# A change to a kernel

A Trainium2 kernel in raw Bass. Each change is traced through the code before it is run; then its result is given, and at the end why.

## The inputs

The reference program's inputs, by name, type and shape:

~~~text
x: float32 [8, 128, 512]
ctx_4096: float32 [8, 128, 512]
mask_1x1xSxS2_ff0: float32 [1, 1, 128, 128]
L0_xattn_Wq: float32 [512, 512]
L0_xattn_Wk: float32 [512, 128]
L0_xattn_Wv: float32 [512, 128]
L0_xattn_Wo: float32 [512, 512]
L0_ffn_W_base: float32 [512, 512]
L0_ffn_b_base: float32 [512]
L0_ffn_W_router: float32 [8, 512]
L0_ffn_A_stack: float32 [8, 16, 512]
L0_ffn_B_stack: float32 [8, 512, 16]
L1_xattn_Wq: float32 [512, 512]
L1_xattn_bq: float32 [512]
L1_xattn_Wk: float32 [512, 512]
L1_xattn_bk: float32 [512]
L1_xattn_Wv: float32 [512, 512]
L1_xattn_bv: float32 [512]
L1_xattn_interference: float32 [16, 4, 4]
L1_xattn_amp: float32 [1]
L1_xattn_Wo: float32 [512, 512]
L1_xattn_bo: float32 [512]
L1_ffn_W_base: float32 [512, 512]
L1_ffn_b_base: float32 [512]
L1_ffn_W_router: float32 [8, 512]
L1_ffn_b_router: float32 [8]
L1_ffn_lora_A: float32 [8, 512, 16]
L1_ffn_lora_B: float32 [8, 16, 512]
L2_ffn_w1: int32 [5504, 64]
L2_ffn_s1: float32 [11008]
L2_ffn_w2: int32 [5504, 64]
L2_ffn_s2: float32 [11008]
L2_ffn_w3: int32 [5504, 64]
L2_ffn_s3: float32 [11008]
L3_xattn_q_proj_w: float32 [4096, 512]
L3_xattn_k_proj_w: float32 [1024, 512]
L3_xattn_v_proj_w: float32 [1024, 512]
L3_xattn_o_proj_w: float32 [512, 4096]
L3_xattn_q_norm_w: float32 [128]
L3_xattn_k_norm_w: float32 [128]
L3_ffn_route_w: float32 [8, 512]
L3_ffn_A: float32 [8, 16, 512]
L3_ffn_Bw: float32 [8, 512, 16]
~~~

## The kernel

This version passes the check below. Parts that the changes do not touch are left out, as marked.

~~~python
from contextlib import ExitStack
import numpy as np
import concourse.bass as bass
from concourse import mybir
from concourse.alu_op_type import AluOpType as ALU
ACT = mybir.ActivationFunctionType
AX = mybir.AxisListType
F32 = mybir.dt.float32
F32R = mybir.dt.float32r
F16 = mybir.dt.float16
BF16 = mybir.dt.bfloat16
I32 = mybir.dt.int32
U32 = mybir.dt.uint32
P = 128
B = 8
D = 512
KC = D // P
TOK = B * P
HALF = TOK // 2
HB = B // 2
EPS = 1e-5
# ... lines 22 to 28 left out
def split_passes(nc, out, stationary, moving, first, last):
    for n, (s, m) in enumerate(PASSES):
        ins = nc.tensor.matmul(out, stationary[s], moving[m], start=first and n == 0, stop=last and n == 2)
    return ins
def fp(ap):
    return ap.bitcast(F32)
def load_inputs(nc, c, d):
    with ExitStack() as ctx:
        raw = ctx.enter_context(nc.sbuf_tensor("ctx_raw", [P, KC, TOK], F32))
        loaded = c.sem("in_loaded")
        ctx_loaded = c.sem("ctx_loaded")
        high = c.sem("ctx_high")
# ... lines 41 to 70 left out
    n.stats_done, n.mv_done, n.var_ready = c.sem(t + "stats_done"), c.sem(t + "mv_done"), c.sem(t + "var_ready")
# ... lines 72 to 92 left out
def norm_transpose(nc, c, d, t, xnT, bias=None):
# ... lines 94 to 161 left out
def small_head_attention(nc, c, d, layer, xnT):
# ... lines 163 to 168 left out
    SCALE = (8 if own_kv else 16) ** -0.5
    N = B * SG
    t = f"a{layer}_"
    with ExitStack() as ctx:
        def sb(name, shape, dt=F32):
            return ctx.enter_context(nc.sbuf_tensor(t + name, shape, dt))
        def pair(name, shape, dt=F32R):
            return sb(name + "_hi", shape, dt), sb(name + "_lo", shape, dt)
        def sem(name):
            return c.sem(t + name)
        kTm = pair("kTm", [P, MASKS, TOK])
        qT = pair("qT", [P, 4 if own_kv else 1, TOK])
        wq, wk, wv, wo = pair("wq", [P, KC, P]), pair("wk", [P, KC, P]), pair("wv", [P, KC, P]), pair("wo", [P, D])
# ... lines 182 to 195 left out
        prob = sb("prob", [P, 2, HALF])
        pT = pair("pT", [P, 2, HALF], F16)
        o_raw, o_inv, o_sb = sb("o_raw", [P, 2, P]), sb("o_inv", [P, 2, HEADS]), sb("o_sb", [P, 2, P])
        oT = pair("oT", [P, 2, P])
        once_loaded = sem("once_loaded")
# ... lines 201 to 208 left out
        m_full = sem("m_full")
        m_high = sem("m_high")
        m_free = sem("m_free")
# ... lines 212 to 215 left out
        s_free = sem("s_free")
        p_ready = sem("p_ready")
# ... lines 218 to 223 left out
        S, PT, OB, M = c.bank[0:2], c.bank[2:4], c.bank[4:6], c.bank[6:8]
# ... lines 225 to 227 left out
        order = (["fq", "fk", "fv", "fb"] if own_kv else []) + ["q0", "q1"] + (["k0", "k1", "v0", "v1"] if own_kv else [])
# ... lines 229 to 231 left out
        by_act = [x for x in order if x[0] != "o" and x != "fb"]
        assert len(ahead) % 2 == 0 and len(order) % 2 == 0
        def tile(g, name):
            return ahead.index(name) if name in ahead else g * len(order) + (len(ahead) + order.index(name))
        def high(g, name):
            return ahead.index(name) if name in ahead else g * len(by_act) + (len(ahead) + by_act.index(name))
        def bank_of(name):
            return M[(ahead.index(name) if name in ahead else order.index(name)) % 2]
# ... lines 240 to 270 left out
            def split(raw, parts, highs, done):
                one = c.ones[:, 0:1].broadcast_to([P, raw.shape[1]]) if raw.ndim == 2 else \
                    c.ones[:, 0:1].unsqueeze(2).broadcast_to([P, raw.shape[1], raw.shape[2]])
                nc.gpsimd.tensor_tensor(parts[0], raw, one, ALU.mult).then_inc(split_high, 1)
                pool.wait_ge(split_high, highs + 1)
                nc.gpsimd.tensor_tensor(parts[1], raw, fp(parts[0]), ALU.subtract).then_inc(done, 1)
# ... lines 277 to 315 left out
            def take(g, name):
                pe.wait_ge(m_free, tile(g, name) + 1)
                return bank_of(name)
            def transposed(g, name, w, rhs, half):
                bank = take(g, name)
                for k in range(KC):
                    ins = split_passes(nc, bank[:, :], [x[:, k, :] for x in w],
                                       [x[:, k, half * HALF:(half + 1) * HALF] for x in rhs], k == 0, k == KC - 1)
                ins.then_inc(m_full, 1)
# ... lines 325 to 478 left out
        def _(dve):
# ... lines 480 to 492 left out
            def values(g, half):
                dve.wait_ge(m_high, high(g, f"v{half}") + 1)
                for u in range(HB):
# ... lines 496 to 498 left out
                    if own_kv:
                        src = src.rearrange("p (h e m) -> p h m e", h=4, m=4)
                        first = first.rearrange("p (h m) e -> p h m e", h=4)
# ... lines 502 to 520 left out
            with dve.Fori(0, KC) as g:
# ... lines 522 to 540 left out
                else:
                    for half in range(2):
                        dve.wait_ge(m_high, high(g, f"q{half}") + 1)
                        cols = slice(half * HALF, (half + 1) * HALF)
                        nc.vector.tensor_tensor(qT[1][:, 0, cols], bank_of(f"q{half}")[:, :], fp(qT[0][:, 0, cols]),
                                                ALU.subtract).then_inc(m_free, 1)
                for n in range(N + 5):
# ... lines 548 to 558 left out
                    if ends(n - 2) is not None:
# ... lines 560 to 562 left out
                        sums = OB[r][:, 0:HEADS * VW].rearrange("p (h w) -> p h w", w=VW)
# ... lines 564 to 567 left out
                        if own_kv:
                            out = o_sb[:, r, :].rearrange("p (h e m) -> p h m e", h=4, m=4)
                            raw = o_raw[:, r, :].rearrange("p (h m e) -> p h m e", h=4, m=4)
                            inv = o_inv[:, r, :].rearrange("p (h m) -> p h m", h=4).unsqueeze(3).broadcast_to([P, 4, 4, DV])
                        else:
                            out = o_sb[:, r, :].rearrange("p (h e) -> p h e", h=HEADS)
                            raw = o_raw[:, r, :].rearrange("p (h e) -> p h e", h=HEADS)
                            inv = o_inv[:, r, :].unsqueeze(2).broadcast_to([P, HEADS, DV])
# ... lines 576 to 588 left out
class Chain:
    def __init__(self, eng, sem, base):
        self.eng, self.sem, self.base, self.n = eng, sem, base, 0
    def __call__(self, ins):
        ins.then_inc(self.sem, 1)
        self.n += 1
        self.eng.wait_ge(self.sem, self.base + self.n)
def moe_ffn(nc, c, d, layer):
    W = HB
    base = layer != 3
# ... lines 599 to 601 left out
    with ExitStack() as ctx:
        def sb(name, shape, dt=F32):
            return ctx.enter_context(nc.sbuf_tensor(t + name, shape, dt))
        def pair(name, shape, dt=F32R):
            return sb(name + "_hi", shape, dt), sb(name + "_lo", shape, dt)
        def sem(name):
            return c.sem(t + name)
        n = layernorm_steps(nc, c, t, ctx, W)
        xnT = pair("xnT", [P, W, KC, P])
# ... lines 611 to 613 left out
        if base:
            w0_raw, w0 = sb("w0_raw", [P, KC, D]), pair("w0", [P, KC, D])
# ... lines 616 to 620 left out
        index, index_f = sb("index", [P, W, EXPERTS], U32), sb("index_f", [P, W, EXPERTS])
# ... lines 622 to 633 left out
        gap_ready, exp_ready = sem("gap_ready"), sem("exp_ready")
# ... lines 635 to 702 left out
        def _(dve):
# ... lines 704 to 713 left out
            with dve.Fori(0, B // W) as it:
# ... lines 715 to 720 left out
                for u in range(W):
                    dve.wait_ge(h_full, it * W + (u + 1))
                    if layer == 1:
                        ins = nc.vector.tensor_tensor(logits[:, u, :], c.bank[u][:, LR:NA], router_bias[:, :], ALU.add)
# ... lines 725 to 762 left out
                for u in range(W):
                    ins = nc.vector.tensor_tensor(hs[:, u, :].rearrange("p (e r) -> p e r", e=EXPERTS),
# ... lines 765 to 777 left out
def context_attention(nc, c, d):
    W = HB
    t = "a2_"
    with ExitStack() as ctx:
        def sb(name, shape, dt=F32):
            return ctx.enter_context(nc.sbuf_tensor(t + name, shape, dt))
        def pair(name, shape, dt=F32R):
            return sb(name + "_hi", shape, dt), sb(name + "_lo", shape, dt)
        def sem(name):
            return c.sem(t + name)
        n = layernorm_steps(nc, c, t, ctx, W)
        xnT = pair("xnT", [P, W, KC, P])
        raw = sb("raw", [P, W, D])
        cx = pair("cx", [P, W, D])
        minus_max, sums, inv = sb("minus_max", [P, W]), sb("sums", [P, W]), sb("inv", [P, W])
        prob = sb("prob", [P, W, P])
# ... lines 794 to 796 left out
        s_full, max_ready, p_ready, inv_ready = sem("s_full"), sem("max_ready"), sem("p_ready"), sem("inv_ready")
# ... lines 798 to 876 left out
def gated_ffn(nc, c, d, xnT):
    t = "f2_"
    with ExitStack() as ctx:
        def sb(name, shape, dt=F32):
            return ctx.enter_context(nc.sbuf_tensor(t + name, shape, dt))
        def pair(name, shape, dt=F32R):
            return sb(name + "_hi", shape, dt), sb(name + "_lo", shape, dt)
        def sem(name):
            return c.sem(t + name)
# ... lines 886 to 926 left out
        def _(pool):
            def scale(ch):
                pool.wait_ge(scales_loaded, ch * 96 + 96)
                for w in range(3):
                    pool.wait_ge(as_float, ch * 3 + (w + 1))
                    nc.gpsimd.tensor_tensor(weight[:, w, :], weight[:, w, :], scales[:, w, :], ALU.mult).then_inc(weight_ready, 1)
            def low(ch):
                for w in range(3):
# ... lines 935 to 938 left out
                    nc.gpsimd.tensor_tensor(parts[w][1][:, :], weight[:, w, :], fp(parts[w][0][:, :]),
                                            ALU.subtract).then_inc(w_low if w < 2 else w2_low, 1)
# ... lines 941 to 944 left out
        def _(pe):
            def chunk(ch):
                pe.wait_ge(w_low, ch * 2 + 2)
                for half in range(2):
                    pe.wait_ge(hidden_ready, ch * 2 + (half + 1))
                    for w in range(2):
                        for k in range(KC):
                            ins = split_passes(nc, UP[2 * half + w][:, :], [x[:, k * P:(k + 1) * P] for x in parts[w]],
                                               [x[:, k, half * HALF:(half + 1) * HALF] for x in xnT], k == 0, k == KC - 1)
                        ins.then_inc(up_full, 1)
                pe.wait_ge(w2_low, ch + 1)
                for b in range(B):
                    if b % HB == 0:
                        pe.wait_ge(h_low, ch * 2 + (b // HB + 1))
                    pe.wait_ge(added, ch * B + (b + 1))
                    split_passes(nc, OUT[b % 4][:, :], [x[:, b * P:(b + 1) * P] for x in hT], [x[:, :] for x in parts[2]],
                                 True, True).then_inc(out_full, 1)
            with pe.Fori(0, HCH) as ch:
                chunk(ch)
        @block.scalar
        def _(act):
            def high(ch, w):
                act.wait_ge(weight_ready, ch * 3 + (w + 1))
                nc.scalar.copy(parts[w][0][:, :], weight[:, w, :]).then_inc(w_high if w < 2 else w2_high, 1)
            def to_float(ch):
                for w in range(3):
                    act.wait_ge(unpacked, ch * 3 + (w + 1))
                    nc.scalar.copy(weight[:, w, :], packed[:, w, :]).then_inc(as_float, 1)
            def chunk(ch, more):
                if more:
# ... lines 975 to 977 left out
                for half in range(2):
# ... lines 979 to 981 left out
                    nc.scalar.copy(hT[0][:, half * HALF:(half + 1) * HALF], hidden[:, half, :]).then_inc(h_high, 1)
                if more:
                    act.wait_ge(up_full, ch * 4 + 4)
                    high(ch + 1, 0)
                    high(ch + 1, 1)
                    act.wait_ge(out_full, ch * B + B)
                    high(ch + 1, 2)
            to_float(0)
            high(0, 0)
            high(0, 1)
            high(0, 2)
            with act.Fori(0, LAST) as ch:
# ... lines 994 to 996 left out
        def _(dve):
            def unpack(ch):
                dve.wait_ge(packed_loaded, ch * 16 + 16)
                for w in range(3):
                    by = shifts[:, 0:1].broadcast_to([P, D]) if w < 2 else shifts[:, 1:1 + D]
# ... lines 1002 to 1005 left out
            def chunk(ch, more):
                if more:
                    unpack(ch + 1)
                for half in range(2):
                    dve.wait_ge(up_full, ch * 4 + (2 * half + 2))
                    dve.wait_ge(gate_ready, ch * 2 + (half + 1))
                    nc.vector.tensor_tensor(hidden[:, half, :], UP[2 * half + 1][:, :], gate[:, half, :], ALU.mult).then_inc(hidden_ready, 1)
                    dve.wait_ge(h_high, ch * 2 + (half + 1))
                    cols = slice(half * HALF, (half + 1) * HALF)
                    nc.vector.tensor_tensor(hT[1][:, cols], hidden[:, half, :], fp(hT[0][:, cols]), ALU.subtract).then_inc(h_low, 1)
                for b in range(B):
                    dve.wait_ge(out_full, ch * B + (b + 1))
                    nc.vector.tensor_tensor(c.x[:, b, :], OUT[b % 4][:, :], c.x[:, b, :], ALU.add).then_inc(added, 1)
            dve.sem_inc(hidden_ready, 2)
            dve.sem_inc(added, 4)
            dve.wait_ge(shifts_loaded, 16)
            unpack(0)
# ... lines 1023 to 1034 stand in the diff
        def pair(name, shape, dt=F32R):
            return sb(name + "_hi", shape, dt), sb(name + "_lo", shape, dt)
# ... lines 1037 to 1051 stand in the diff
        minus_max, sums, inv = sb("minus_max", [P, 3, H]), sb("sums", [P, 3, H]), sb("inv", [P, 3, H])
        prob = sb("prob", [P, 3, H, P])
        pT = pair("pT", [P, HALF])
        oT = pair("oT", [P, H, P])
        once_loaded = sem("once_loaded")
# ... lines 1057 to 1090 stand in the diff
            sp.dma_start(norms[:, :], d["L3_norms"]).then_inc(once_loaded, 16)
            sp.dma_start(mask[:, :], d["mask"]).then_inc(once_loaded, 16)
            def load(g, name, width):
                sp.dma_start(raw[:, 0:width], d[name][bass.ds(g, 1)].rearrange("a p n -> (a p) n")).then_inc(raw_loaded, 16)
            load(0, "L3_wkv", 2 * D)
            sp.wait_ge(raw_split, 1)
            load(0, "L3_wq", 4 * D)
            sp.wait_ge(raw_split, 2)
            load(0, "L3_wo", 4 * D)
            with sp.Fori(1, G) as g:
                sp.wait_ge(raw_split, g * 3)
                load(g, "L3_wkv", 2 * D)
                sp.wait_ge(raw_split, g * 3 + 1)
                load(g, "L3_wq", 4 * D)
                sp.wait_ge(raw_split, g * 3 + 2)
# ... lines 1106 to 1196 stand in the diff
                        ins.then_inc(s_full, 1)
                    if 0 <= n - 4 < N:
# ... lines 1199 to 1208 stand in the diff
                        pe.wait_ge(pT_low, g * N + (b + 1))
                        split_passes(nc, OB[b % 2][:, :], [x[:, b, :] for x in v], [x[:, :] for x in pT], True, True).then_inc(o_full, 1)
                    if 0 <= n - 2 < N:
                        b = n - 2
                        pe.wait_ge(p_ready, g * N + (b + 1))
# ... lines 1214 to 1245 stand in the diff
                            ins = nc.scalar.activation(prob[:, n % 3, h, :], prob[:, n % 3, h, :], ACT.Exp,
                                                       bias=minus_max[:, n % 3, h:h + 1], accum_out=sums[:, n % 3, h:h + 1])
                        ins.then_inc(exp_ready, 1)
                    if 0 <= n - 2 < N:
                        b = n - 2
                        act.wait_ge(pT_full, g * N + (b + 1))
                        nc.scalar.copy(pT[0][:, :], PT[b % 2][:, :]).then_inc(pT_high, 1)
                    if 0 <= n - 3 < N:
# ... lines 1254 to 1324 stand in the diff
                        nc.vector.tensor_tensor(pT[1][:, :], PT[b % 2][:, :], fp(pT[0][:, :]), ALU.subtract).then_inc(pT_low, 1)
                    if 0 <= n - 3 < N:
                        b = n - 3
                        dve.wait_ge(o_high, g * N + (b + 1))
                        nc.vector.tensor_tensor(oT[1][:, :, :], OB[b % 2][:, :].rearrange("p (h t) -> p h t", h=H),
# ... lines 1330 to 1337 stand in the diff
        in_use = []
        def new_semaphore(name):
            in_use.append(nc.alloc_semaphore(name))
            return in_use[-1]
        def clear_semaphores():
            nc.clear_and_free_semaphores(in_use)
            in_use.clear()
            nc.all_engine_barrier()
        c.sem = new_semaphore
        c.x = ctx.enter_context(nc.sbuf_tensor("x", [P, B, D], F32))
        c.ctxT = [ctx.enter_context(nc.sbuf_tensor(f"ctxT_{n}", [P, KC, TOK], F32R)) for n in ("hi", "lo")]
        c.consts = ctx.enter_context(nc.sbuf_tensor("consts_sb", [P, CONSTS], F32))
        c.ones = ctx.enter_context(nc.sbuf_tensor("ones", [P, P], F32))
        c.scratch = ctx.enter_context(nc.sbuf_tensor("scratch", [P, 1], F32))
        c.minus_half = ctx.enter_context(nc.sbuf_tensor("minus_half", [P, 40], F32))
        c.ident = c.consts[:, IDENT:IDENT + P]
        c.bank = [ctx.enter_context(nc.psum_tensor(f"bank{n}", [P, HALF], F32)) for n in range(8)]
        load_inputs(nc, c, d)
        def with_xnT(t, body, bias=None):
            with ExitStack() as inner:
                xnT = [inner.enter_context(nc.sbuf_tensor(f"{t}_{n}", [P, KC, TOK], F32R)) for n in ("xnT_hi", "xnT_lo")]
                norm_transpose(nc, c, d, t + "_", xnT, bias)
                body(xnT)
        steps = [
            lambda: with_xnT("n0", lambda xnT: small_head_attention(nc, c, d, 0, xnT)),
            lambda: moe_ffn(nc, c, d, 0),
            lambda: with_xnT("n1", lambda xnT: small_head_attention(nc, c, d, 1, xnT), "L1_bo"),
            lambda: moe_ffn(nc, c, d, 1),
            lambda: context_attention(nc, c, d),
            lambda: with_xnT("n2", lambda xnT: gated_ffn(nc, c, d, xnT)),
            lambda: with_xnT("n3", lambda xnT: wide_head_attention(nc, c, d, xnT)),
            lambda: moe_ffn(nc, c, d, 3),
        ]
        for n, step in enumerate(steps):
# ... lines 1372 to 1375 left out
def layouts(a):
# ... lines 1377 to 1381 left out
    o["ctxT"] = rows(ctx.transpose(2, 0, 1).reshape(D, TOK))
# ... lines 1383 to 1391 left out
    inter = np.broadcast_to(f["L1_xattn_interference"].reshape(KC, 4, 1, 4, 4), (KC, 4, 8, 4, 4))
    o["L1_inter"] = inter.reshape(KC, P, 4).transpose(1, 0, 2)
    o["L1_amp"] = np.broadcast_to(f["L1_xattn_amp"].reshape(1, 1), (P, 1))
# ... lines 1395 to 1423 left out
    wq = f["L3_xattn_q_proj_w"].reshape(8, 4 * P, KC, P).transpose(0, 3, 2, 1)
    o["L3_wq"] = wq.reshape(8, P, 4 * D)
    wkv = [f[f"L3_xattn_{n}_proj_w"].reshape(8, P, KC, P).transpose(0, 3, 2, 1).reshape(8, P, D) for n in "kv"]
# ... lines 1427 to 1440 left out
~~~

## The check

Each version is built for the chip and then run in the instruction-level simulator with its race detector on. The run must end, and the outputs must be finite and agree with the reference within bounds. A version can fail by a data race, a semaphore race, a deadlock, NaN or inf, wrong values, a read of memory that it has not written, or a refusal by the build. The simulator fills memory that was never written with NaN and refuses most reads of bytes that still belong to an earlier tile. The race detector takes semaphore waits and drains, with what follows from them, as order. Queue order serves between TensorE's matmuls and transposes, except in the row-tile case below; on another engine it does not order a compute instruction's write after an earlier compute instruction's read, whatever the distance. It also counts as data races, when nothing orders them, two engines on one PSUM bank and 32-partition quadrant, reads included; two matmuls from different row tiles of one tiling mode into one bank and quadrant; and two Pool instructions in which different Q7 cores both read or both write the same 16 partitions, the cores being counted from each operand's start partition. A wait on an engine's compute instruction covers its earlier compute instructions. Most reads of SBUF or PSUM bytes last written under another tensor's name are refused, padding included.

## Change 1, to the kernel above

~~~diff
--- before.py
+++ after.py
@@ -1023,12 +1023,44 @@
             with dve.Fori(0, LAST) as ch:
                 chunk(ch, True)
             chunk(LAST, False)
+class Place:
+    def __init__(self, base, names):
+        self.base, self.names = base, names
+    def __call__(self, name):
+        return self.base + self.names.index(name)
 def wide_head_attention(nc, c, d, xnT):
     G, H = 8, 4
     t = "a3_"
-    SCALE = P ** -0.5
     N = B
-    LAGS = 5
+    TICKS = N + 5
+    LATE = {0: ["q10"], 1: ["q11"], 2: ["q12", "s10"], 3: ["q13", "s11"]}
+    EARLY = {8: ["k0", "k1"], 9: ["sk0", "v0", "sk1", "v1"], 10: ["q00", "w0", "q01"],
+             11: ["r0", "q02", "s00"], 12: ["r1", "q03", "w1", "s01"]}
+    early = [x for n in sorted(EARLY) for x in EARLY[n]]
+    body = []
+    for n in range(TICKS):
+        body += [f"o{n - 4}"] if 0 <= n - 4 < N else []
+        body += LATE.get(n, []) + EARLY.get(n, [])
+    assert len(early) % 2 == 0 and len(body) % 2 == 0
+    def by_act(names):
+        return [x for x in names if x[0] in "kqw"]
+    def squares(names):
+        return [x for x in names if x[0] in "kq"]
+    class Where:
+        def __init__(self, g):
+            first = g is None
+            names = early if first else body
+            def base(f):
+                return 0 if first else g * len(f(body)) + len(f(early))
+            self.tile = Place(base(list), names)
+            self.high = Place(base(by_act), by_act(names))
+            self.square = Place(base(squares), squares(names))
+            self.names = names
+        def bank(self, name):
+            return M[self.names.index(name) % 2]
+        def ring(self, name):
+            return squares(self.names).index(name) % 2
+    M = c.bank[6:8]
     with ExitStack() as ctx:
         def sb(name, shape, dt=F32):
             return ctx.enter_context(nc.sbuf_tensor(t + name, shape, dt))
@@ -1037,15 +1069,15 @@
         def sem(name):
             return c.sem(t + name)
         raw = sb("raw", [P, 4 * D])
-        wq, wo = pair("wq", [P, KC, H * P]), pair("wo", [P, H, D])
-        wkv = pair("wkv", [P, 2 * KC, P])
+        wq, wo = pair("wq", [P, KC * H * P]), pair("wo", [P, H * D])
+        wkv = pair("wkv", [P, 2 * KC * P])
         norms = sb("norms", [P, 2])
         mask = sb("mask", [P, P])
         square = sb("square", [P, 2, HALF])
         qT = pair("qT", [P, H, TOK])
         kT = pair("kT", [P, TOK])
         v = pair("v", [P, B, P])
-        held = sb("held", [P, TOK])
+        held_k, held_v = sb("held_k", [P, TOK]), sb("held_v", [P, TOK])
         diag = sb("diag", [P, HB, P])
         var_q, rq = sb("var_q", [P, B, H]), sb("rq", [P, B, H])
         var_k, rk = sb("var_k", [P, B]), sb("rk", [P, B])
@@ -1057,34 +1089,21 @@
         raw_loaded = sem("raw_loaded")
         raw_high = sem("raw_high")
         raw_split = sem("raw_split")
-        m_full, m_high = sem("m_full"), sem("m_high")
+        m_full = sem("m_full")
+        m_high = sem("m_high")
         m_free = sem("m_free")
-        ss_done = sem("ss_done")
-        var_ready = sem("var_ready")
-        rms_ready = sem("rms_ready")
-        rq_ready, diag_ready = sem("rq_ready"), sem("diag_ready")
-        k_high, k_low = sem("k_high"), sem("k_low")
+        k_summed, q_summed = sem("k_summed"), sem("q_summed")
+        var_k_ready, var_q_ready = sem("var_k_ready"), sem("var_q_ready")
+        rk_ready, rq_ready = sem("rk_ready"), sem("rq_ready")
+        diag_ready = sem("diag_ready")
+        k_normed, k_high, k_low = sem("k_normed"), sem("k_high"), sem("k_low")
         s_full = sem("s_full")
         s_free = sem("s_free")
         max_ready, exp_ready, inv_ready = sem("max_ready"), sem("exp_ready"), sem("inv_ready")
         p_ready = sem("p_ready")
         pT_full, pT_high, pT_low = sem("pT_full"), sem("pT_high"), sem("pT_low")
         o_full, o_high, o_low = sem("o_full"), sem("o_high"), sem("o_low")
-        S, PT, OB, M = c.bank[0:2], c.bank[2:4], c.bank[4:6], c.bank[6:8]
-        order = ["v0", "v1", "w0", "w1", "k0", "k1"] + [f"q{h}{a}" for h in range(2) for a in range(H)] + ["r0", "r1"]
-        order += [f"o{b}" for b in range(B)]
-        by_act = [x for x in order if x[0] in "wkq"]
-        squares = [x for x in order if x[0] in "kq"]
-        USES = 2 + N
-        assert len(order) % 2 == 0 and len(squares) % 2 == 0
-        def tile(g, name):
-            return g * len(order) + order.index(name)
-        def high(g, name):
-            return g * len(by_act) + by_act.index(name)
-        def squared(g, name):
-            return g * len(squares) + squares.index(name)
-        def bank_of(name):
-            return M[order.index(name) % 2]
+        S, PT, OB = c.bank[0:2], c.bank[2:4], c.bank[4:6]
         block = ctx.enter_context(nc.Block())
         @block.sync
         def _(sp):
@@ -1106,91 +1125,110 @@
                 load(g, "L3_wo", 4 * D)
         @block.gpsimd
         def _(pool):
-            def split(g, n, w, width):
-                pool.wait_ge(raw_loaded, g * 48 + (n * 16 + 16))
-                nc.gpsimd.tensor_tensor(w[0], raw[:, 0:width], c.ones[:, 0:1].broadcast_to([P, width]), ALU.mult).then_inc(raw_high, 1)
-                pool.wait_ge(raw_high, g * 3 + (n + 1))
-                nc.gpsimd.tensor_tensor(w[1], raw[:, 0:width], fp(w[0]), ALU.subtract).then_inc(raw_split, 1)
-            def flat(w):
-                return [x[:, :, :].rearrange("p a n -> p (a n)") for x in w]
-            def split_kv_q(g):
-                split(g, 0, flat(wkv), 2 * D)
-                split(g, 1, flat(wq), 4 * D)
-            def group(g):
-                split(g, 2, flat(wo), 4 * D)
-                pool.wait_ge(var_ready, g * 2 + 1)
-                nc.gpsimd.tensor_tensor(rk[:, :], var_k[:, :], c.minus_half[:, 0:B], ALU.pow).then_inc(rms_ready, 1)
-                pool.wait_ge(var_ready, g * 2 + 2)
-                nc.gpsimd.tensor_tensor(rq[:, :, :].rearrange("p b h -> p (b h)"), var_q[:, :, :].rearrange("p b h -> p (b h)"),
-                                        c.minus_half[:, 0:B * H], ALU.pow).then_inc(rms_ready, 1)
-                for b in range(B):
-                    pool.wait_ge(inv_ready, g * N + (b + 1))
-                    pool.wait_ge(exp_ready, g * N + (b + 1))
-                    nc.gpsimd.tensor_tensor(prob[:, b % 3, :, :], prob[:, b % 3, :, :],
-                                            inv[:, b % 3, :].unsqueeze(2).broadcast_to([P, H, P]), ALU.mult).then_inc(p_ready, 1)
-            split_kv_q(0)
-            group(0)
-            with pool.Fori(1, G) as g:
-                pool.wait_ge(m_free, tile(g - 1, f"o{B - 1}") + 3)
-                split_kv_q(g)
-                group(g)
+            def split(g, slab, piece):
+                w, first, pieces = ((wkv, 0, 2), (wq, 2, 4), (wo, 6, 4))[slab]
+                cols = slice(piece * D, (piece + 1) * D)
+                if piece == 0:
+                    pool.wait_ge(raw_loaded, g * 48 + (slab * 16 + 16))
+                nc.gpsimd.tensor_tensor(w[0][:, cols], raw[:, cols], c.ones[:, 0:1].broadcast_to([P, D]), ALU.mult).then_inc(raw_high, 1)
+                pool.wait_ge(raw_high, g * 10 + (first + piece + 1))
+                ins = nc.gpsimd.tensor_tensor(w[1][:, cols], raw[:, cols], fp(w[0][:, cols]), ALU.subtract)
+                if piece == pieces - 1:
+                    ins.then_inc(raw_split, 1)
+            def factors(g, name):
+                if name[:2] == "sk":
+                    half = int(name[2])
+                    cols = slice(half * HB, (half + 1) * HB)
+                    pool.wait_ge(var_k_ready, g * 2 + (half + 1))
+                    nc.gpsimd.tensor_tensor(rk[:, cols], var_k[:, cols], c.minus_half[:, 0:HB], ALU.pow).then_inc(rk_ready, 1)
+                elif name[0] == "s":
+                    half, j = int(name[1]), int(name[2])
+                    part = slice(half * HB, (half + 1) * HB), slice(2 * j, 2 * j + 2)
+                    pool.wait_ge(var_q_ready, g * 4 + (2 * half + j + 1))
+                    nc.gpsimd.tensor_tensor(rq[:, part[0], part[1]], var_q[:, part[0], part[1]],
+                                            c.minus_half[:, 0:2 * HB].rearrange("p (b a) -> p b a", b=HB), ALU.pow).then_inc(rq_ready, 1)
+            def attention(g, w, more):
+                work = {0: [(2, 0), (2, 1)], 1: [(2, 2)], 2: [(2, 3)]}
+                if more:
+                    work |= {5: [(0, 0), (0, 1)], 6: [(1, 0)], 7: [(1, 1)], 8: [(1, 2)], 9: [(1, 3)]}
+                for n in range(TICKS):
+                    if 0 <= n - 1 < N:
+                        b = n - 1
+                        pool.wait_ge(inv_ready, g * N + (b + 1))
+                        nc.gpsimd.tensor_tensor(prob[:, b % 3, :, :], prob[:, b % 3, :, :],
+                                                inv[:, b % 3, :].unsqueeze(2).broadcast_to([P, H, P]), ALU.mult).then_inc(p_ready, 1)
+                    for name in LATE.get(n, []):
+                        factors(g, name)
+                    for slab, piece in work.get(n, []):
+                        if (slab, piece) == (2, 0):
+                            pool.wait_ge(m_free, w.tile.base + 2)
+                        if (slab, piece) == (1, 0):
+                            pool.wait_ge(m_free, w.tile("q13") + 3)
+                        split(g if slab == 2 else g + 1, slab, piece)
+                    if more:
+                        for name in EARLY.get(n, []):
+                            factors(g + 1, name)
+            for piece in range(2):
+                split(0, 0, piece)
+            for piece in range(4):
+                split(0, 1, piece)
+            for name in early:
+                factors(0, name)
+            with pool.Fori(0, G - 1) as g:
+                attention(g, Where(g), True)
+            attention(G - 1, Where(G - 1), False)
         @block.tensor
         def _(pe):
-            def take(g, name):
-                pe.wait_ge(m_free, tile(g, name) + 1)
-                return bank_of(name)
-            def transposed(g, name, w, rhs, half):
-                bank = take(g, name)
+            def project(w, name, weights, rhs, half):
+                bank = w.bank(name)
                 for k in range(KC):
-                    ins = split_passes(nc, bank[:, :], [x[k] for x in w], [x[:, k, half * HALF:(half + 1) * HALF] for x in rhs],
+                    ins = split_passes(nc, bank[:, :], [x[k] for x in weights], [x[:, k, half * HALF:(half + 1) * HALF] for x in rhs],
                                        k == 0, k == KC - 1)
                 ins.then_inc(m_full, 1)
-            def sums_of_squares(g, name):
-                half = int(name[1])
-                pe.wait_ge(m_high, high(g, name) + 1)
-                for u in range(HB):
-                    b = half * HB + u
-                    out = S[0][:, b:b + 1] if name[0] == "k" else S[1][:, b * H + int(name[2]):b * H + int(name[2]) + 1]
-                    ins = nc.tensor.matmul(out, square[:, squares.index(name) % 2, u * P:(u + 1) * P], c.ones[:, 0:1],
-                                           start=True, stop=True)
-                ins.then_inc(ss_done, 1)
-            pe.wait_ge(once_loaded, 32)
-            with pe.Fori(0, G) as g:
-                pe.wait_ge(raw_split, g * 3 + 1)
-                for half in range(2):
-                    transposed(g, f"v{half}", [[x[:, KC + k, :] for k in range(KC)] for x in wkv], c.ctxT, half)
-                for half in range(2):
-                    bank = take(g, f"w{half}")
-                    pe.wait_ge(m_free, tile(g, f"v{half}") + 3)
+            def tile(g, w, name):
+                pe.wait_ge(m_free, w.tile(name) + 1)
+                bank = w.bank(name)
+                kind, half = name[0], int(name[-1] if name[:2] == "sk" else name[1])
+                if kind in "kv":
+                    if name == "k0":
+                        pe.wait_ge(raw_split, g * 3 + 1)
+                    o = 0 if kind == "k" else KC
+                    project(w, name, [[x[:, (o + k) * P:(o + k + 1) * P] for k in range(KC)] for x in wkv], c.ctxT, half)
+                elif kind == "q":
+                    if name == "q00":
+                        pe.wait_ge(raw_split, g * 3 + 2)
+                    a = int(name[2])
+                    project(w, name, [[x[:, (k * H + a) * P:(k * H + a + 1) * P] for k in range(KC)] for x in wq], xnT, half)
+                elif kind == "w":
+                    pe.wait_ge(m_free, w.tile(f"v{half}") + 3)
                     for u in range(HB):
                         b = half * HB + u
-                        ins = nc.tensor.transpose(bank[:, u * P:(u + 1) * P], held[:, b * P:(b + 1) * P], c.ident)
+                        ins = nc.tensor.transpose(bank[:, u * P:(u + 1) * P], held_v[:, b * P:(b + 1) * P], c.ident)
                     ins.then_inc(m_full, 1)
-                for half in range(2):
-                    transposed(g, f"k{half}", [[x[:, k, :] for k in range(KC)] for x in wkv], c.ctxT, half)
-                pe.wait_ge(raw_split, g * 3 + 2)
-                pe.wait_ge(s_free, g * USES + 1)
-                before = ["k0", "k1"]
-                for half in range(2):
-                    for a in range(H):
-                        transposed(g, f"q{half}{a}", [[x[:, k, a * P:(a + 1) * P] for k in range(KC)] for x in wq], xnT, half)
-                        name = before.pop(0)
-                        sums_of_squares(g, name)
-                        before.append(f"q{half}{a}")
-                for name in before:
-                    sums_of_squares(g, name)
-                for half in range(2):
-                    bank = take(g, f"r{half}")
+                elif kind == "r":
                     pe.wait_ge(diag_ready, g * 2 + (half + 1))
                     nc.tensor.matmul(bank[:, :], c.ones[:, :], diag[:, :, :].rearrange("p a n -> p (a n)"),
                                      start=True, stop=True).then_inc(m_full, 1)
-                for n in range(N + LAGS):
+                else:
+                    of = [f"k{half}"] if name[:2] == "sk" else [f"q{half}{2 * int(name[2]) + i}" for i in range(2)]
+                    pe.wait_ge(m_high, w.high(of[-1]) + 1)
+                    for i, q in enumerate(of):
+                        for u in range(HB):
+                            col = u * len(of) + i
+                            ins = nc.tensor.matmul(bank[:, col:col + 1], square[:, w.ring(q), u * P:(u + 1) * P], c.ones[:, 0:1],
+                                                   start=True, stop=True)
+                    ins.then_inc(m_full, 1)
+            def attention(g, w, more):
+                for n in range(TICKS):
                     if n < N:
-                        if n == 0:
+                        b = n
+                        if b == 0:
                             pe.wait_ge(k_low, g * 2 + 2)
-                            pe.wait_ge(m_free, tile(g, "q13") + 3)
-                        pe.wait_ge(s_free, g * USES + (n + 3))
-                        tok = slice(n * P, (n + 1) * P)
+                            pe.wait_ge(m_free, w.tile.base + 2)
+                        if b == HB:
+                            pe.wait_ge(m_free, w.tile("q13") + 3)
+                        pe.wait_ge(s_free, g * N + (n + 1))
+                        tok = slice(b * P, (b + 1) * P)
                         for h in range(H):
                             ins = split_passes(nc, S[n % 2][:, h * P:(h + 1) * P], [x[:, h, tok] for x in qT], [x[:, tok] for x in kT],
                                                True, True)
@@ -1199,10 +1237,11 @@
                         b = n - 4
                         if b == 0:
                             pe.wait_ge(raw_split, g * 3 + 3)
-                        bank = take(g, f"o{b}")
+                        pe.wait_ge(m_free, w.tile(f"o{b}") + 1)
                         pe.wait_ge(o_low, g * N + (b + 1))
                         for h in range(H):
-                            ins = split_passes(nc, bank[:, :], [x[:, h, :] for x in oT], [x[:, h, :] for x in wo], h == 0, h == H - 1)
+                            ins = split_passes(nc, w.bank(f"o{b}")[:, :], [x[:, h, :] for x in oT],
+                                               [x[:, h * D:(h + 1) * D] for x in wo], h == 0, h == H - 1)
                         ins.then_inc(m_full, 1)
                     if 0 <= n - 3 < N:
                         b = n - 3
@@ -1214,32 +1253,43 @@
                         for h in range(H):
                             ins = nc.tensor.transpose(PT[b % 2][:, h * P:(h + 1) * P], prob[:, b % 3, h, :], c.ident)
                         ins.then_inc(pT_full, 1)
+                    for name in LATE.get(n, []):
+                        tile(g, w, name)
+                    if more:
+                        for name in EARLY.get(n, []):
+                            tile(g + 1, w, name)
+            pe.wait_ge(once_loaded, 32)
+            for name in early:
+                tile(0, Where(None), name)
+            with pe.Fori(0, G - 1) as g:
+                attention(g, Where(g), True)
+            attention(G - 1, Where(G - 1), False)
         @block.scalar
         def _(act):
-            def copy_and_square(g, name, out, factor):
-                half = int(name[1])
-                act.wait_ge(m_full, tile(g, name) + 1)
-                if out is not None:
-                    nc.scalar.activation(out, bank_of(name)[:, :], ACT.Copy, scale=factor)
-                act.wait_ge(ss_done, squared(g, name) + 1)
-                nc.scalar.activation(square[:, squares.index(name) % 2, :], bank_of(name)[:, :], ACT.Square).then_inc(m_high, 1)
-            act.sem_inc(ss_done, 2)
-            act.wait_ge(once_loaded, 32)
-            with act.Fori(0, G) as g:
-                for half in range(2):
-                    act.wait_ge(m_full, tile(g, f"w{half}") + 1)
-                    nc.scalar.copy(v[0][:, half * HB:(half + 1) * HB, :], bank_of(f"w{half}")[:, :]
-                                   .rearrange("p (b n) -> p b n", b=HB)).then_inc(m_high, 1)
-                for half in range(2):
-                    copy_and_square(g, f"k{half}", None, None)
-                for half in range(2):
-                    for a in range(H):
-                        copy_and_square(g, f"q{half}{a}", qT[0][:, a, half * HALF:(half + 1) * HALF], norms[:, 0:1])
-                for half in range(2):
-                    act.wait_ge(m_free, tile(g, f"r{half}") + 3)
+            def tile(g, w, name):
+                kind, half = name[0], int(name[1]) if name[:2] != "sk" else 0
+                bank = w.bank(name)
+                if kind == "w":
+                    act.wait_ge(m_full, w.tile(name) + 1)
+                    nc.scalar.copy(v[0][:, half * HB:(half + 1) * HB, :], bank[:, :].rearrange("p (b n) -> p b n", b=HB)).then_inc(m_high, 1)
+                elif kind in "kq":
+                    act.wait_ge(m_full, w.tile(name) + 1)
+                    if kind == "q":
+                        nc.scalar.activation(qT[0][:, int(name[2]), half * HALF:(half + 1) * HALF], bank[:, :], ACT.Copy, scale=norms[:, 0:1])
+                    if w.ring(name) == 0:
+                        if kind == "k":
+                            act.wait_ge(q_summed, g * 4 + 1)
+                        elif name == "q00":
+                            act.wait_ge(k_summed, g * 2 + 2)
+                        else:
+                            act.wait_ge(q_summed, g * 4 + (2 * half + int(name[2]) // 2 + 1))
+                    nc.scalar.activation(square[:, w.ring(name), :], bank[:, :], ACT.Square).then_inc(m_high, 1)
+                elif kind == "r":
+                    act.wait_ge(k_normed, g * 2 + (half + 1))
                     cols = slice(half * HALF, (half + 1) * HALF)
-                    nc.scalar.copy(kT[0][:, cols], held[:, cols]).then_inc(k_high, 1)
-                for n in range(N + LAGS):
+                    nc.scalar.copy(kT[0][:, cols], held_k[:, cols]).then_inc(k_high, 1)
+            def attention(g, w, more):
+                for n in range(TICKS):
                     if n < N:
                         act.wait_ge(max_ready, g * N + (n + 1))
                         for h in range(H):
@@ -1254,71 +1304,92 @@
                         b = n - 3
                         act.wait_ge(o_full, g * N + (b + 1))
                         nc.scalar.copy(oT[0][:, :, :], OB[b % 2][:, :].rearrange("p (h t) -> p h t", h=H)).then_inc(o_high, 1)
+                    for name in LATE.get(n, []):
+                        tile(g, w, name)
+                    if more:
+                        for name in EARLY.get(n, []):
+                            tile(g + 1, w, name)
+            act.sem_inc(q_summed, 1)
+            act.wait_ge(once_loaded, 32)
+            for name in early:
+                tile(0, Where(None), name)
+            with act.Fori(0, G - 1) as g:
+                attention(g, Where(g), True)
+            attention(G - 1, Where(G - 1), False)
         @block.vector
         def _(dve):
-            dve.sem_inc(m_free, 2)
-            dve.sem_inc(s_free, 2)
-            dve.wait_ge(once_loaded, 32)
-            with dve.Fori(0, G) as g:
-                for half in range(2):
-                    dve.wait_ge(m_full, tile(g, f"v{half}") + 1)
-                    nc.vector.tensor_copy(held[:, half * HALF:(half + 1) * HALF], bank_of(f"v{half}")[:, :]).then_inc(m_free, 1)
-                for half in range(2):
-                    dve.wait_ge(m_high, high(g, f"w{half}") + 1)
+            def diagonal(half):
+                nc.vector.tensor_tensor(diag[:, :, :], c.ident.unsqueeze(1).broadcast_to([P, HB, P]),
+                                        rk[:, half * HB:(half + 1) * HB].unsqueeze(2).broadcast_to([P, HB, P]),
+                                        ALU.mult).then_inc(diag_ready, 1)
+            def key_low(g, half):
+                cols = slice(half * HALF, (half + 1) * HALF)
+                dve.wait_ge(k_high, g * 2 + (half + 1))
+                nc.vector.tensor_tensor(kT[1][:, cols], held_k[:, cols], fp(kT[0][:, cols]), ALU.subtract).then_inc(k_low, 1)
+            def tile(g, w, name):
+                bank = w.bank(name)
+                if name[:2] == "sk":
+                    half = int(name[2])
+                    dve.wait_ge(m_full, w.tile(name) + 1)
+                    nc.vector.tensor_scalar(var_k[:, half * HB:(half + 1) * HB], bank[:, 0:HB], 1.0 / P, EPS,
+                                            ALU.mult, ALU.add).then_inc(var_k_ready, 1)
+                    dve.wait_ge(var_k_ready, g * 2 + (half + 1))
+                    dve.sem_inc(m_free, 1)
+                    dve.sem_inc(k_summed, 1)
+                    return
+                kind, half = name[0], int(name[1])
+                cols = slice(half * HALF, (half + 1) * HALF)
+                if kind == "s":
+                    j = int(name[2])
+                    dve.wait_ge(m_full, w.tile(name) + 1)
+                    nc.vector.tensor_scalar(var_q[:, half * HB:(half + 1) * HB, 2 * j:2 * j + 2],
+                                            bank[:, 0:2 * HB].rearrange("p (b a) -> p b a", a=2), P * EPS, None,
+                                            ALU.add).then_inc(var_q_ready, 1)
+                    dve.wait_ge(var_q_ready, g * 4 + (2 * half + j + 1))
+                    dve.sem_inc(m_free, 1)
+                    dve.sem_inc(q_summed, 1)
+                    if half == 0:
+                        key_low(g, j)
+                elif kind == "v":
+                    dve.wait_ge(m_full, w.tile(name) + 1)
+                    nc.vector.tensor_copy(held_v[:, cols], bank[:, :]).then_inc(m_free, 1)
+                elif kind == "w":
                     part = slice(half * HB, (half + 1) * HB)
-                    nc.vector.tensor_tensor(v[1][:, part, :], bank_of(f"w{half}")[:, :].rearrange("p (b n) -> p b n", b=HB),
-                                            fp(v[0][:, part, :]), ALU.subtract).then_inc(m_free, 1)
-                for half in range(2):
-                    dve.wait_ge(m_high, high(g, f"k{half}") + 1)
-                    nc.vector.tensor_scalar(held[:, half * HALF:(half + 1) * HALF], bank_of(f"k{half}")[:, :], norms[:, 1:2], None,
-                                            ALU.mult).then_inc(m_free, 1)
-                for half in range(2):
-                    for a in range(H):
-                        name = f"q{half}{a}"
-                        cols = slice(half * HALF, (half + 1) * HALF)
-                        dve.wait_ge(m_high, high(g, name) + 1)
-                        nc.vector.scalar_tensor_tensor(qT[1][:, a, cols], bank_of(name)[:, :], norms[:, 0:1], fp(qT[0][:, a, cols]),
-                                                       ALU.mult, ALU.subtract).then_inc(m_free, 1)
-                        if name == "q01":
-                            dve.wait_ge(ss_done, squared(g, "k1") + 3)
-                            nc.vector.tensor_scalar(var_k[:, :], S[0][:, 0:B], 1.0 / P, EPS, ALU.mult, ALU.add).then_inc(var_ready, 1)
-                        if name == "q10":
-                            dve.wait_ge(rms_ready, g * 2 + 1)
-                            nc.vector.tensor_tensor(diag[:, :, :], c.ident.unsqueeze(1).broadcast_to([P, HB, P]),
-                                                    rk[:, 0:HB].unsqueeze(2).broadcast_to([P, HB, P]), ALU.mult).then_inc(diag_ready, 1)
-                dve.wait_ge(ss_done, squared(g, "q13") + 3)
-                nc.vector.tensor_scalar(var_q[:, :, :].rearrange("p b h -> p (b h)"), S[1][:, 0:B * H], 1.0 / P, EPS,
-                                        ALU.mult, ALU.add).then_inc(var_ready, 1)
-                dve.wait_ge(var_ready, g * 2 + 2)
-                dve.sem_inc(s_free, 2)
-                for half in range(2):
-                    dve.wait_ge(m_full, tile(g, f"r{half}") + 1)
+                    dve.wait_ge(m_high, w.high(name) + 1)
+                    nc.vector.tensor_tensor(v[1][:, part, :], bank[:, :].rearrange("p (b n) -> p b n", b=HB), fp(v[0][:, part, :]),
+                                            ALU.subtract).then_inc(m_free, 1)
+                elif kind == "k":
+                    dve.wait_ge(m_high, w.high(name) + 1)
+                    nc.vector.tensor_scalar(held_k[:, cols], bank[:, :], norms[:, 1:2], None, ALU.mult).then_inc(m_free, 1)
+                elif kind == "q":
+                    a = int(name[2])
+                    dve.wait_ge(m_high, w.high(name) + 1)
+                    nc.vector.scalar_tensor_tensor(qT[1][:, a, cols], bank[:, :], norms[:, 0:1], fp(qT[0][:, a, cols]),
+                                                   ALU.mult, ALU.subtract).then_inc(m_free, 1)
+                    if name == "q00":
+                        dve.wait_ge(rk_ready, g * 2 + 1)
+                        diagonal(0)
+                elif kind == "r":
+                    dve.wait_ge(m_full, w.tile(name) + 1)
                     if half == 0:
-                        nc.vector.tensor_tensor(diag[:, :, :], c.ident.unsqueeze(1).broadcast_to([P, HB, P]),
-                                                rk[:, HB:B].unsqueeze(2).broadcast_to([P, HB, P]), ALU.mult).then_inc(diag_ready, 1)
-                    cols = slice(half * HALF, (half + 1) * HALF)
-                    nc.vector.tensor_tensor(held[:, cols], bank_of(f"r{half}")[:, :], held[:, cols], ALU.mult).then_inc(m_free, 1)
-                for half in range(2):
-                    cols = slice(half * HALF, (half + 1) * HALF)
-                    dve.wait_ge(k_high, g * 2 + (half + 1))
-                    nc.vector.tensor_tensor(kT[1][:, cols], held[:, cols], fp(kT[0][:, cols]), ALU.subtract).then_inc(k_low, 1)
-                dve.wait_ge(rms_ready, g * 2 + 2)
-                nc.vector.tensor_scalar(rq[:, :, :], rq[:, :, :], SCALE, None, ALU.mult).then_inc(rq_ready, 1)
-                dve.wait_ge(rq_ready, g + 1)
-                for n in range(N + LAGS):
+                        dve.wait_ge(rk_ready, g * 2 + 2)
+                        diagonal(1)
+                    nc.vector.tensor_tensor(held_k[:, cols], bank[:, :], held_k[:, cols], ALU.mult).then_inc(k_normed, 1)
+                    dve.wait_ge(k_normed, g * 2 + (half + 1))
+                    dve.sem_inc(m_free, 1)
+            def attention(g, w, more):
+                for n in range(TICKS):
                     if n < N:
                         r = n % 3
+                        if n % HB == 0:
+                            dve.wait_ge(rq_ready, g * 4 + (2 * (n // HB) + 2))
                         dve.wait_ge(s_full, g * N + (n + 1))
                         for h in range(H):
                             ins = nc.vector.scalar_tensor_tensor(prob[:, r, h, :], S[n % 2][:, h * P:(h + 1) * P], rq[:, n, h:h + 1],
                                                                  mask[:, :], ALU.mult, ALU.add)
                         ins.then_inc(s_free, 1)
-                        dve.wait_ge(s_free, g * USES + (n + 5))
+                        dve.wait_ge(s_free, g * N + (n + 3))
                         nc.vector.tensor_reduce(minus_max[:, r, :], prob[:, r, :, :], AX.X, ALU.max, negate=True).then_inc(max_ready, 1)
-                    if 0 <= n - 1 < N:
-                        r = (n - 1) % 3
-                        dve.wait_ge(exp_ready, g * N + n)
-                        nc.vector.reciprocal(inv[:, r, :], sums[:, r, :]).then_inc(inv_ready, 1)
                     if 0 <= n - 2 < N:
                         b = n - 2
                         dve.wait_ge(pT_high, g * N + (b + 1))
@@ -1330,8 +1401,24 @@
                                                 fp(oT[0][:, :, :]), ALU.subtract).then_inc(o_low, 1)
                     if 0 <= n - 4 < N:
                         b = n - 4
-                        dve.wait_ge(m_full, tile(g, f"o{b}") + 1)
-                        nc.vector.tensor_tensor(c.x[:, b, :], bank_of(f"o{b}")[:, :], c.x[:, b, :], ALU.add).then_inc(m_free, 1)
+                        dve.wait_ge(m_full, w.tile(f"o{b}") + 1)
+                        nc.vector.tensor_tensor(c.x[:, b, :], w.bank(f"o{b}")[:, :], c.x[:, b, :], ALU.add).then_inc(m_free, 1)
+                    if n < N:
+                        dve.wait_ge(exp_ready, g * N + (n + 1))
+                        nc.vector.reciprocal(inv[:, n % 3, :], sums[:, n % 3, :]).then_inc(inv_ready, 1)
+                    for name in LATE.get(n, []):
+                        tile(g, w, name)
+                    if more:
+                        for name in EARLY.get(n, []):
+                            tile(g + 1, w, name)
+            dve.sem_inc(m_free, 2)
+            dve.sem_inc(s_free, 2)
+            dve.wait_ge(once_loaded, 32)
+            for name in early:
+                tile(0, Where(None), name)
+            with dve.Fori(0, G - 1) as g:
+                attention(g, Where(g), True)
+            attention(G - 1, Where(G - 1), False)
 def build(nc, d, upto=range(8)):
     with ExitStack() as ctx:
         c = Chip()
~~~

### Trace

1. The hunks, in the diff's order.
- Schedule tables: `early` (16 names), `body` (30 names), and `Where` giving tile, high and ring indices on banks `M` = 6, 7.
- Buffers: `wq`, `wo`, `wkv` flattened; `held` becomes `held_k` and `held_v`.
- - Semaphores: `k_summed`, `q_summed`, `var_k_ready`, `var_q_ready`, `rk_ready`, `k_normed` replace `ss_done`, `var_ready`, `rms_ready`.
- Pool: splits in pieces of 512 columns, `pow` per part, 7 loop trips plus a tail.
- TensorE: sums of squares become tiles in `M`; prologue over `early`.
- ScalarE: waits on `q_summed` and `k_summed` before Square.
- VectorE: `tile`, the scale folded into `var_q`, the reciprocal moved.

2. Indices. `early`: k0 0, k1 1, sk0 2, v0 3, sk1 4, v1 5, q00 6, w0 7, q01 8, r0 9, q02 10, s00 11, r1 12, q03 13, w1 14, s01 15. An even index uses `M[0]`, an odd one `M[1]`. `by_act(early)`: k0 0, k1 1, q00 2, w0 3, q01 4, q02 5, q03 6, w1 7. The ring alternates 0, 1 over k0, k1, q00, q01, q02, q03. `body`: q10 0, q11 1, q12 2, s10 3, q13 4, s11 5, o0 to o4 6 to 10, k0 11, k1 12, o5 13, and on to s01 29. Both lengths are even, so the assert holds.

3. Does SBUF still fit? Per partition in KiB: x 16, ctxT 32, xnT 32, raw 8, wq 16, wo 16, wkv 8, square 4, qT 32, kT 8, v 8, held pair 8, diag 2, prob 6, pT 4, oT 4, in all 204 KiB = 208896 bytes. Adding mask 512, ones 512 and small tensors 636 (4, 160, 8, 128, 128, 32, 32, 144) gives 210556. The Trainium skill, "SBUF — State Buffer", gives about 208 KiB usable. That leaves about 2,300 bytes for `consts` and padding, and the identity alone takes 512. `CONSTS` is in lines left out, so the total cannot be closed; the printed tensors fit.

4. Operands. Pool touches only SBUF, every operand from partition 0, so each Q7 core stays on its own partitions. Each VectorE instruction takes at most one PSUM tensor input. The sum matmuls write `bank[:, col:col + 1]` with `start=True, stop=True`, so the cleared bits lose no accumulation. The scale: (ss + P·EPS)^-0.5 equals (ss/P + EPS)^-0.5 · P^-0.5, which matches the removed `SCALE`.

5. Pool prologue. Each subtract follows `pool.wait_ge(raw_high, g * 10 + (first + piece + 1))`, values 1, 2 for slab 0 and 3 to 6 for slab 1. `raw_split` rides on the last piece and covers the earlier ones. The reload of `raw` waits `raw_split` 1, and slab 1 waits `raw_loaded` 32. Pool then runs `factors` for sk0 and sk1 (`var_k_ready` 1, 2) and stops at s00 on `var_q_ready` 1.

6. Prologue tiles 0 to 5, with `m_free` starting at 2.
- k0, k1: ScalarE squares after `m_full` 1, 2; its wait on `q_summed` 1 is met by its own `act.sem_inc(q_summed, 1)`. VectorE reads the bank after `m_high` 1, 2, so the two readers never share it.
- sk0 on `M[0]` waits `m_free` 3 (k0 drained) and `m_high` 1. VectorE writes `var_k[:, 0:4]`, waits `var_k_ready` 1, then increments `m_free` and `k_summed`; that wait also covers its earlier instructions.
- v0 waits 4, sk1 waits 5, v1 waits 6, each naming the tile two back on the same bank. `k_summed` reaches 2.

7. Tiles 6 to 9.
- q00: the Square into ring 0 waits `k_summed` 2, after both sk reads. VectorE waits `m_high` 3, then `rk_ready` 1, and writes `diag`.
- w0 waits `m_free` 8, which covers the write of `held_v[:, 0:512]` at tile 3.
- q01: the Square into ring 1 has no wait of its own. Is the sk1 read of ring 1 finished? The `k_summed` 2 wait at q00 precedes it on ScalarE and follows `m_full` 5, so it is.
- r0 waits `m_free` 10 and `diag_ready` 1. `diagonal(1)` overwrites `diag` after `m_full` 10, the matmul that read it. The in-place product on `held_k` follows the `var_k_ready` waits that cover the k0 write. `k_normed` 1 releases the `kT[0]` copy, and `m_free` reaches 12.
No unordered pair appears up to here.

8. Tile 10, q02, precedes s00 in `EARLY[11]`: `["r0", "q02", "s00"]`. Can every engine pass it?
- TensorE waits `m_free` 11, projects into `M[0]`, `m_full` = 11. It then runs s00 (`m_free` 12, `m_high` 5), `m_full` = 12, and stops at r1 on `m_free` 13.
- ScalarE copies into `qT[0]`, finds ring 0, and takes `act.wait_ge(q_summed, g * 4 + (2 * half + int(name[2]) // 2 + 1))`, which is 0 + 0 + 1 + 1 = 2. `q_summed` holds 1.
- The only other increment is `dve.sem_inc(q_summed, 1)` in the branch `kind == "s"`, first reached at s00.
- VectorE walks `early` in order and at q02 executes `dve.wait_ge(m_high, w.high(name) + 1)`, value 6. `m_high` is 5, and the sixth increment is attached to the Square that ScalarE holds back.
ScalarE waits for VectorE's s00, VectorE cannot reach s00 before q02, and q02 waits for ScalarE. The cycle does not depend on timing.

9. What else runs before everything stops? The sync engine loads `L3_wo` after `raw_split` 2, then waits for 3; Pool sits at `var_q_ready` 1 and never splits slab 2. The s00 matmuls read rings 0 and 1, and the blocked Square never overwrites ring 0. These last accesses are all ordered.

10. Remaining places. `LATE[2]` is `["q12", "s10"]`: q12 waits `q_summed` g·4 + 4, raised at s10, which again follows it on VectorE. In the tail, `Where(G - 1)` still indexes the full `body`, with base 7·30 + 16 = 226. With `more` false, k0 and k1 are skipped, so after o4 `m_free` = 2 + 226 + 11 = 239, while o5 waits 226 + 13 + 1 = 240. That is a further stall. The removed `pool.wait_ge(exp_ready, ...)` is covered, since `inv_ready` follows VectorE's `exp_ready` wait. The unguarded split of slab 0 at tick 5 lies beyond the first stall.

11. Weighing. The cycle at q02 in the prologue of layer 3 attention is certain on every schedule and is met before the cycle at q12 and the count mismatch at o5. No race shows in tiles 0 to 11. A refusal for space would come earlier, but it rests on the unseen `CONSTS`, and the printed sizes leave about 2,300 bytes. The version is expected to build and then hang, with ScalarE on `q_summed` 2 and VectorE on `m_high` 6.

Verdict before the run: it deadlocks (chance of passing: 1 in 100).

### Result

The version deadlocked.

~~~text
DeadlockException: Deadlock detected!
simulate(): machine quiescent with 14 timeline(s) still parked — deadlock:
  Core 0: DVE waits for ACT, ACT waits for DVE.
  The program has branches, so an instruction said to be still to come may never run.
  Core 0: DVE is stuck at I-7910 (TensorScalarPtr, kernel.py:1367): a3_m_high (Sem113) is 5 and must be >= 6. ACT I-7594 (Activation, kernel.py:1286) would add 1, but ACT is stuck at it; 18 more instructions would add to it.
  Core 0: ACT is stuck at I-7594 (Activation, ke
~~~

## Trying a fix

Step 8 gives the cycle: `a3_m_high` 5, needed 6, is VectorE at q02; ScalarE's cut line is its Square behind `q_summed` 2. A repair can put s00 before q02 and, by step 10, s10 before q12, and index the tail without skipped tiles.

~~~diff
--- before.py
+++ after.py
@@ -1034,7 +1034,7 @@
     N = B
     TICKS = N + 5
-    LATE = {0: ["q10"], 1: ["q11"], 2: ["q12", "s10"], 3: ["q13", "s11"]}
+    LATE = {0: ["q10"], 1: ["q11"], 2: ["s10", "q12"], 3: ["q13", "s11"]}
     EARLY = {8: ["k0", "k1"], 9: ["sk0", "v0", "sk1", "v1"], 10: ["q00", "w0", "q01"],
-             11: ["r0", "q02", "s00"], 12: ["r1", "q03", "w1", "s01"]}
+             11: ["r0", "s00", "q02"], 12: ["r1", "q03", "w1", "s01"]}
     early = [x for n in sorted(EARLY) for x in EARLY[n]]
     body = []
@@ -1042,5 +1042,6 @@
         body += [f"o{n - 4}"] if 0 <= n - 4 < N else []
         body += LATE.get(n, []) + EARLY.get(n, [])
-    assert len(early) % 2 == 0 and len(body) % 2 == 0
+    tail, final = [x for x in body if x not in early], G - 1
+    assert len(early) % 2 == 0 and len(body) % 2 == 0 and len(tail) % 2 == 0
     def by_act(names):
         return [x for x in names if x[0] in "kqw"]
@@ -1050,5 +1051,5 @@
         def __init__(self, g):
             first = g is None
-            names = early if first else body
+            names = early if first else tail if g is final else body
             def base(f):
                 return 0 if first else g * len(f(body)) + len(f(early))
~~~

s00 and s10 need only squares made before them, and r0 still precedes the `k_high` wait in s00, so both cycles close. The tail keeps base 226 and has 14 names; o5 becomes tile 237 and waits `m_free` 238, which o3 supplies. Only `Where(G - 1)` matches `final`. The remaining risk is a race in the attention loop that the early stall hid; the printed waits appear to order it. Chance of passing: 85 in 100.

The patched version passed the check.

The run confirms that the build, the order and the results hold with s00 before q02, s10 before q12 and a 14-name tail; it was not run on a chip. The patch cures the stalls without a new wait. It gives up an overlap: TensorE no longer projects q12 while ScalarE makes the square of q11, which s10 reads. At q02 change 1 had no such overlap, since the wait for `m_free` 11 already followed the square of q01. Neither the s10 swap nor `tail` was tested alone.

## Why change 1 failed

The rule comes from the code: a wait is never met when its increment stands behind a wait for an instruction that the waiting engine issues only after that wait. The cycle is independent of timing, so a chip would hang too (not run).

Before the change, `ss_done` was raised by TensorE with the matmuls that read `square`, so the release of a ring slot waited only for tiles that VectorE drains before the one being squared.

The trace in hindsight. Step 8 decided it. That `q_summed` stood at 1 against 2 follows from the code; the printed message breaks off before it names ScalarE's semaphore.

Step 10 is false in "The unguarded split of slab 0 at tick 5". At tick 0 Pool takes `pool.wait_ge(m_free, w.tile.base + 2)`, value 18 for g = 0. That follows all 16 `early` tiles, among them k0, k1, v0 and v1, the readers of `wkv`. Its other counts hold: g·4 + 4 at q12, and 239 against 240 at o5, a stall that no run reached.

Step 3 rested on the left-out `CONSTS`; the patched version built and passed, so the space doubt is settled.

To carry over. When a change interleaves tiles so that a buffer's reader is listed after the tile that overwrites it, follow each new wait to the instruction that raises it and check that this instruction does not stand behind a wait for something that the waiting engine does only after the new wait. When a last trip skips names, recount the semaphore indices for that trip.
